# A change to a kernel

A Trainium2 kernel in raw Bass. Each change is traced through the code before it is run; then its result is given, and at the end why.

## The inputs

From the reference program:

~~~python
kernel_name = 'mk_prb_d4_jaxref_r8_b8c64a'
~~~

The reference program's inputs, by name, type and shape:

~~~text
L0_attn_x: float32 [16, 256, 128]
L0_attn_norm_weight: float32 [128]
L0_attn_Wk: float32 [64, 128]
L0_attn_Wv: float32 [128, 128]
L0_attn_Wq: float32 [64, 128]
L0_attn_eta: float32 [64]
L0_attn_Wout: float32 [128, 128]
L0_ffn_W1: float32 [512, 128]
L0_ffn_b1: float32 [512]
L0_ffn_W2: float32 [128, 512]
L0_ffn_b2: float32 [128]
L1_attn_norm_g: float32 [128]
L1_attn_norm_b: float32 [128]
L1_attn_qw: float32 [128, 128]
L1_attn_kw: float32 [128, 128]
L1_attn_vw: float32 [128, 128]
L1_attn_ow: float32 [128, 128]
L1_attn_ob: float32 [128]
L1_attn_ffn_norm_g: float32 [128]
L1_attn_ffn_norm_b: float32 [128]
L1_attn_w1: float32 [256, 128]
L1_attn_b1: float32 [256]
L1_attn_w2: float32 [128, 256]
L1_attn_b2: float32 [128]
L1_ffn_gate_w: float32 [128, 4]
L1_ffn_gate_b: float32 [4]
L1_ffn_dp_w1: float32 [128, 64]
L1_ffn_dp_b1: float32 [64]
L1_ffn_dp_w2: float32 [64, 1]
L1_ffn_dp_b2: float32 [1]
L1_ffn_ew1: float32 [4, 128, 256]
L1_ffn_eb1: float32 [4, 256]
L1_ffn_ew2: float32 [4, 256, 128]
L1_ffn_eb2: float32 [4, 128]
L2_attn_mem_W: float32 [128, 128]
L2_attn_mem_b: float32 [128]
L2_attn_P: float32 [10, 128]
L2_attn_Wi: float32 [128, 128]
L2_attn_bi: float32 [128]
L2_attn_Wl1: float32 [128, 128]
L2_attn_bl1: float32 [128]
L2_attn_Wl2: float32 [128, 128]
L2_attn_bl2: float32 [128]
L2_attn_Wo: float32 [128, 128]
L2_attn_bo: float32 [128]
L2_attn_fgate: float32 [1]
L2_attn_lrate: float32 [1]
L2_attn_Wg: float32 [128, 256]
L2_attn_bg: float32 [128]
L2_attn_W1: float32 [512, 128]
L2_attn_b1: float32 [512]
L2_attn_W2: float32 [128, 512]
L2_attn_b2: float32 [128]
L2_attn_g1: float32 [128]
L2_attn_be1: float32 [128]
L2_attn_g2: float32 [128]
L2_attn_be2: float32 [128]
L2_attn_g3: float32 [128]
L2_attn_be3: float32 [128]
L2_ffn_gate: float32 [128, 8]
L2_ffn_W1: float32 [8, 128, 512]
L2_ffn_b1: float32 [8, 512]
L2_ffn_W2: float32 [8, 512, 128]
L2_ffn_b2: float32 [8, 128]
L2_ffn_Ws1: float32 [128, 512]
L2_ffn_bs1: float32 [512]
L2_ffn_Ws2: float32 [512, 128]
L2_ffn_bs2: float32 [128]
L3_attn_w_qkv: float32 [384, 128]
L3_attn_b_qkv: float32 [384]
L3_attn_w_out: float32 [128, 128]
L3_attn_b_out: float32 [128]
L3_ffn_w1: float32 [8, 128, 512]
L3_ffn_b1: float32 [8, 512]
L3_ffn_w2: float32 [8, 512, 128]
L3_ffn_b2: float32 [8, 128]
L3_ffn_gate_w: float32 [128, 8]
L3_ffn_gate_b: float32 [8]
~~~

## The kernel

This version passes the check below. Parts that the changes do not touch are left out, as marked.

~~~python
import itertools
from collections import namedtuple
from contextlib import ExitStack
import numpy as np
import concourse.bass as bass
from concourse import mybir
ALU = mybir.AluOpType
ACT = mybir.ActivationFunctionType
F32 = mybir.dt.float32
I32 = mybir.dt.int32
BF16 = mybir.dt.bfloat16
AX = mybir.AxisListType.X
T = 4096
NB, S = 16, 256
# ... lines 15 to 106 left out
def program(nc, xT, early, wts, bia, con, m1, m2, m3, outT):
    with ExitStack() as ctx:
# ... lines 109 to 2170 left out
                    if i > 1:
                        e.wait_ge(*e3_o(i - 1))
                    x = e.value_load(EXI[0:1, i:i + 1], min_val=0, max_val=7)
                    e.matmul(o, ohT[:, i:i + 1].broadcast_to((128, 128)), W("b2r"), start=True, stop=False)
                    e.wait_ge(*e3_ra(3 * i + 3))
                    e.wait_ge(*e3_rv(i + 1))
                    for j in range(4):
                        p = e.matmul(o, TMP[:, 2 + i % 2, 128 * j:128 * j + 128], MW[:, bass.ds(x * 512 + (4096 + 128 * j), 128)],
                                     start=False, stop=(j == 3))
                    p.then_inc(e3_y.sem, 1)
        def e3_act(e):
            for s in range(NI + 1):
                if s < NI:
                    e.wait_ge(*e3_t(s + 1))
                    if s > 1:
                        e.wait_ge(*e3_h(s - 1))
                    act(e, TMP[:, 0, 128 * (s % 2):128 * (s % 2) + 128], PS[:, s % 2, 0:128], ACT.Copy).then_inc(e3_x.sem, 1)
                if s > 0:
                    i = s - 1
                    e.wait_ge(*e3_h(i + 1))
                    if i > 1:
                        e.wait_ge(*e3_y(i - 1))
                    for j in range(3):
                        act(e, TMP[:, 2 + i % 2, 128 * j:128 * j + 128], PS[:, 2 + i % 2, 128 * j:128 * j + 128], ACT.Relu,
                            bias=b1t[:, i, j:j + 1]).then_inc(e3_ra.sem, 1)
        def e3_dve(e):
            e.memset(BIG[1][:, 2048:4096], ONES).then_inc(e3_one.sem, 1)
            cp(e, IDB, K("ident"))
            for i in range(2):
                e.memset(TMP[:, 5 + 2 * i:7 + 2 * i, :], 0.0).then_inc(e3_zero.sem, 1)
            e.wait_ge(*e3_zero(2))
            for i in range(2):
                e.memset(V32[i][:, :, :, 8:9], 1.0)
            e.wait_ge(s_sx, 512)
            e.memset(BIG[5][:, 2048:4096], ONES).then_inc(e3_one.sem, 1)
            e.wait_ge(s_m3, 16)
            for s in range(NI + 2):
                if s < NI:
                    if s > 1:
                        e.wait_ge(*e3_h(s - 1))
                    x = e.value_load(EXI[0:1, s:s + 1], min_val=0, max_val=7)
                    e.tensor_copy(TMP[:, 1 + 3 * (s % 2), :], MW[:, bass.ds(x * 512, 512)]).then_inc(e3_w.sem, 1)
                if 0 < s <= NI:
                    i = s - 1
                    e.wait_ge(*e3_ra(3 * i + 3))
                    ts(e, TMP[:, 2 + i % 2, 384:512], PS[:, 2 + i % 2, 384:512], b1t[:, i, 3:4], 0.0, AD, MX).then_inc(e3_rv.sem, 1)
                if s > 1:
                    i = s - 2
                    e.wait_ge(*e3_y(i + 1))
                    cp(e, tile(i), PS[:, 4 + i % 2, 0:128]).then_inc(e3_o.sem, 1)
        d_pt = nc.dram_tensor("d_pt", (NB, 2, 3, 128, 256), BF16).ap()
        s_pw, s_mr = ([sem(f"d_{n_}{i}") for i in range(2)] for n_ in ("pw", "mr"))
        s_st, s_gy = ([sem(f"d_{n_}{i}") for i in range(4)] for n_ in ("st", "gy"))
        s_o = sem("d_o")
        at_parts, at_v, at_m3 = signals("gpsimd", 32, 16, 16)
        at_ms, at_mt, at_s, at_y, at_o = signals("tensor", 256, 16, 256, 128, 16)
        at_mx, at_t, at_rz, at_ct, at_x, at_one = signals("vector", 256, 32, 48, 16, 16, 1)
        at_ex, at_m3c = signals("scalar", 256, 16)
        QROW = (0, 0, 0, 1, 1, 2)
        KROW = (0, 1, 2, 0, 1, 0)
        def build_pool(e, gn, n):
            i = n % 2
            for j, src in ((0, QF3), (1, KF3)):
                x_ = src[:, n * S:(n + 1) * S]
                pq = PQ[i][j]
                if n > 1:
                    e.wait_ge(s_pw[i], 32 * (n // 2))
                cp(e, pq[:, 0, :], x_).then_inc(gv, 1); e.wait_ge(gv, gn.up())
                tt(e, RES, x_, pq[:, 0, :], SU).then_inc(gv, 1); e.wait_ge(gv, gn.up())
                cp(e, pq[:, 1, :], RES).then_inc(gv, 1); e.wait_ge(gv, gn.up())
                tt(e, RES, RES, pq[:, 1, :], SU).then_inc(gv, 1); e.wait_ge(gv, gn.up())
                cp(e, pq[:, 2, :], RES).then_inc(at_parts.sem, 1); e.wait_ge(*at_parts(2 * n + j + 1))
        def parts_sp(e, n):
            for j in range(2):
                e.wait_ge(*at_parts(2 * n + j + 1))
                e.dma_start(d_pt[n, j].rearrange("a p n -> p a n"), PQ[n % 2][j]).then_inc(s_pw[n % 2], 16)
        def set_sp(e, n):
            st_, r0 = qk_set(n), rows(n)
            e.wait_ge(s_pw[n % 2], 32 * (n // 2) + 32)
            if n < 2:
# ... lines 2251 to 2277 stand in the diff
            e.wait_ge(s_o, 16 * NB)
        def maxparts_pool(e, gn, n):
            i = n % 2
            e.wait_ge(*at_mx(16 * n + 16))
            ts(e, MX_[i], MX_[i], -1.0, None, MU).then_inc(gv, 1); e.wait_ge(gv, gn.up())
            if n > 1:
                e.wait_ge(*at_mt(n - 1))
            cp(e, MXB[i][:, :, 0, :], MX_[i]).then_inc(gv, 1); e.wait_ge(gv, gn.up())
            tt(e, MXR, MX_[i], MXB[i][:, :, 0, :], SU).then_inc(gv, 1); e.wait_ge(gv, gn.up())
            cp(e, MXB[i][:, :, 1, :], MXR).then_inc(gv, 1); e.wait_ge(gv, gn.up())
            tt(e, MXR, MXR, MXB[i][:, :, 1, :], SU).then_inc(gv, 1); e.wait_ge(gv, gn.up())
            cp(e, MXB[i][:, :, 2, :], MXR).then_inc(at_m3.sem, 1)
        def attend_pool(e, gn):
            for n in range(5):
                build_pool(e, gn, n)
            e.wait_ge(s_wy, 80)
            e.wait_ge(stage_end, 3 * 32)
            maxparts_pool(e, gn, 0)
            for n in range(NB):
                i = n % 2
                if n + 1 < NB:
                    maxparts_pool(e, gn, n + 1)
                if n > 1:
                    e.wait_ge(*at_y(8 * (n - 1)))
                cp(e, V32[i][:, :, :, 0:8], VF3[:, 2 * n:2 * n + 2, :].rearrange("p a (h d) -> p a h d", d=8)).then_inc(at_v.sem, 1)
                for k in (2 * n, 2 * n + 1):
                    e.indirect_dma_start(YG[:, k, :], None, d_ys,
                                         bass.IndirectOffsetOnAxis(ap=IXP[:, k:k + 1], axis=0)).then_inc(s_gy[n % 4], 16)
                if n + 5 < NB:
                    build_pool(e, gn, n + 5)
        def mbank(m):
            return (3, 4, 7)[m % 3]
        def score_pe(e, n, h):
            m = 16 * n + h
            qs, ks = qk_set(n)
            k48 = slice(rows(n), rows(n) + 48)
            if h == 0:
                e.wait_ge(s_st[n % 4], 192 * (n // 4) + 192)
            if m > 2:
                e.wait_ge(*at_mx(m - 2))
            for a_ in range(2):
                p = mm(e, PS[:, mbank(m), 256 * a_:256 * a_ + 256], qs[k48, head(h), 128 * a_:128 * a_ + 128], ks[k48, head(h), :])
            p.then_inc(at_ms.sem, 1)
        def maxrows_pe(e, n):
            e.wait_ge(*at_m3(n + 1))
            if n > 2:
                e.wait_ge(*at_x(n - 2))
            for a_ in range(2):
                p = mm(e, PS[0:48, 5, 128 * a_:128 * a_ + 128], MXB[n % 2][:, a_].rearrange("p k h -> p (k h)"), IDB)
            p.then_inc(at_mt.sem, 1)
        def weights_pe(e, n, h):
            g = 16 * n + h
            qs, ks = qk_set(n)
            k51 = slice(rows(n), rows(n) + 51)
            if h == 0:
                e.wait_ge(s_mr[n % 2], 16 * (n // 2) + 16)
            if g > 2:
                e.wait_ge(*at_ex(g - 2))
            for jh in range(2):
                p = mm(e, PS[:, g % 3, 256 * jh:256 * jh + 256], ks[k51, head(h), 128 * jh:128 * jh + 128], qs[k51, head(h), :])
            p.then_inc(at_s.sem, 1)
        def values_pe(e, u, jh):
            n, q = u // 4, u % 4
            if jh == 0:
                e.wait_ge(*at_ex(4 * u + 4))
                if q == 0:
                    e.wait_ge(*at_v(n + 1))
                if u > 1 and q % 2 == 0:
                    e.wait_ge(*at_t(u // 2))
            for r in range(4):
                p = mm(e, PS[32 * r:32 * r + 32, 6, 256 * (q % 2):256 * (q % 2) + 256],
                       V32[n % 2][:, jh, head(4 * q + r), :], PTT[(4 * u + r) % 10][:, jh, :], start=(jh == 0), stop=(jh == 1))
            p.then_inc(at_y.sem, 1)
        def out_pe(e, n):
            e.wait_ge(*at_ct(n + 1))
            if n + 2 < NB:
                e.wait_ge(*at_m3c(n + 3))
            if n:
                e.wait_ge(*at_x(n))
            mm(e, PS[:, 5, 0:256], W("w3o"), CT, start=True, stop=False)
            e.wait_ge(s_gy[n % 4], 32 * (n // 4) + 32)
            for a_ in range(2):
                p = mm(e, PS[:, 5, 128 * a_:128 * a_ + 128], YG[:, 2 * n + a_, :], K("ident"), start=False, stop=(a_ == 1))
            p.then_inc(at_o.sem, 1)
        def attend_pe(e):
            for h in range(16):
                score_pe(e, 0, h)
            for h in range(16):
                score_pe(e, 1, h)
                if h == 4:
                    maxrows_pe(e, 0)
            for g in range(16 * NB + 5):
                n, h = g // 16, g % 16
                if n < NB:
                    weights_pe(e, n, h)
                    if n + 2 < NB:
                        score_pe(e, n + 2, h)
                if g > 6 and g % 4 == 3:
                    values_pe(e, g // 4 - 1, 0)
                if g > 7 and g % 4 == 0:
                    values_pe(e, g // 4 - 2, 1)
                if n < NB:
                    if h == 5 and n + 1 < NB:
                        maxrows_pe(e, n + 1)
                    if h == 12 and n:
                        out_pe(e, n - 1)
            out_pe(e, NB - 1)
        def maxrows_act(e, n):
            i = n % 2
            e.wait_ge(*at_mt(n + 1))
# ... lines 2388 to 2393 stand in the diff
            for g in range(16 * NB):
                e.wait_ge(*at_s(g + 1))
                if g > 9:
                    e.wait_ge(*at_y(2 * ((g - 10) // 4) + 2))
                act(e, PTT[g % 10], PS[:, g % 3, :].rearrange("p (a n) -> p a n", a=2), ACT.Exp, scale=ISQ).then_inc(at_ex.sem, 1)
                if g % 16 == 6 and g // 16 + 1 < NB:
                    maxrows_act(e, g // 16 + 1)
        def maxima_dve(e, n, h):
            i, m = n % 2, 16 * n + h
            e.wait_ge(*at_ms(m + 1))
            red(e, MX_[i][:, :, head(h)], PS[:, mbank(m), :].rearrange("p (h n) -> p h n", h=2), MX).then_inc(at_mx.sem, 1)
        def turned_dve(e, n, hf):
            e.wait_ge(*at_y(8 * n + 4 * hf + 4))
            e.transpose(TMP[:, hf, :], PS[:, 6, :]).then_inc(at_t.sem, 1)
        def sums_dve(e, n, hf):
            e.wait_ge(*at_t(2 * n + hf + 1))
            e.reciprocal(ZR[:, 16 * hf:16 * hf + 16].rearrange("p (x b) -> p x b", x=2),
                         TMP[:, hf, :].rearrange("p (x b d) -> p x b d", x=2, d=32)[:, :, :, 8]).then_inc(at_rz.sem, 1)
        def normed_dve(e, n, hf):
            e.wait_ge(*at_rz(3 * n + hf + 1))
            p = tt(e, CX.rearrange("p (b x d) -> p x b d", x=4, d=8)[:, 2 * hf:2 * hf + 2],
                   TMP[:, hf, :].rearrange("p (x b d) -> p x b d", x=2, d=32)[:, :, :, 0:8],
                   ZR[:, 16 * hf:16 * hf + 16].rearrange("p (x b d) -> p x b d", x=2, d=1).broadcast_to((128, 2, 8, 8)), MU)
            if hf:
                p.then_inc(at_rz.sem, 1)
        def back_dve(e, n):
            e.wait_ge(*at_rz(3 * n + 3))
            if n:
                e.wait_ge(*at_o(n))
            e.transpose(CT, CX).then_inc(at_ct.sem, 1)
        def added_out_dve(e, n):
            c0 = n * S
            e.wait_ge(*at_o(n + 1))
            stt(e, X1_[:, c0:c0 + S], PS[:, 5, 0:256], B("bo3"), X1_[:, c0:c0 + S], AD, AD).then_inc(at_x.sem, 1)
        def attend_dve(e, dn):
            e.memset(MW[:, 6144:8192], ONES).then_inc(at_one.sem, 1)
            for n in range(2):
                for h in range(16):
                    maxima_dve(e, n, h)
            for n in range(NB):
                for h in range(16):
                    if n + 2 < NB:
                        maxima_dve(e, n + 2, h)
                    if h == 12:
                        turned_dve(e, n, 0)
                    if h == 13:
                        sums_dve(e, n, 0)
                    if h == 14:
                        normed_dve(e, n, 0)
                    if h == 4 and n:
                        turned_dve(e, n - 1, 1)
                    if h == 5 and n:
                        sums_dve(e, n - 1, 1)
                    if h == 6 and n:
                        normed_dve(e, n - 1, 1)
                    if h == 7 and n:
                        back_dve(e, n - 1)
                    if h == 14 and n:
                        added_out_dve(e, n - 1)
            turned_dve(e, NB - 1, 1)
            sums_dve(e, NB - 1, 1)
            normed_dve(e, NB - 1, 1)
            back_dve(e, NB - 1)
            added_out_dve(e, NB - 1)
        block = ctx.enter_context(nc.Block())
        def f1_(j):
            return W("f1", 128 * j, 128 * j + 128)
        def f2_(j):
            return W("f2", 128 * j, 128 * j + 128)
        @block.sync
        def _(e):
            loads(e)
            tables_sp(e)
            scan_sp(e)
            e.wait_ge(stage_end, 3 * 4)
            e.dma_start(WT[:, :], wts).then_inc(s_w, 16)
            e.wait_ge(stage_end, 3 * 12)
            e.dma_start(MW[:, :], m2).then_inc(s_m2, 16)
            e.wait_ge(stage_end, 3 * 15)
            topk_sp(e)
# ... lines 2474 to 2788 left out
~~~

## The check

Each version is built for the chip and then run in the instruction-level simulator with its race detector on. The run must end, and the outputs must be finite and agree with the reference within bounds. A version can fail by a data race, a semaphore race, a deadlock, NaN or inf, wrong values, a read of memory that it has not written, or a refusal by the build. The simulator fills memory that was never written with NaN and refuses most reads of bytes that still belong to an earlier tile.

## Change 1, to the kernel above

~~~diff
--- before.py
+++ after.py
@@ -2251,27 +2251,24 @@
                 e.wait_ge(*e3_one(2))
             if n == 4:
                 e.wait_ge(*at_one(1))
+                e.wait_ge(*at_ms(1))
             if n > 4:
                 e.wait_ge(*at_s(16 * (n - 4)))
             for j, parts in ((0, QROW), (1, KROW)):
                 for t, part in enumerate(parts):
                     e.dma_start(st_[j][r0 + 8 * t:r0 + 8 * t + 8], d_pt[n, j, part].rearrange("(h d) n -> d h n", d=8)).then_inc(s_st[n % 4], 16)
-        def maxrows_sp(e, n):
+        def maxrows_dma_act(e, n):
             e.wait_ge(*at_m3c(n + 1))
             e.dma_start(qk_set(n)[0][rows(n) + 48:rows(n) + 51], M3[n % 2][0:48, :]).then_inc(s_mr[n % 2], 16)
         def store_sp(e, n):
             e.wait_ge(*at_x(n + 1))
             e.dma_start(outT[:, n * S:(n + 1) * S], X1_[:, n * S:(n + 1) * S]).then_inc(s_o, 16)
         def attend_sp(e):
-            maxrows_sp(e, 0)
-            maxrows_sp(e, 1)
             for n in range(NB):
                 if n + 4 < NB:
                     set_sp(e, n + 4)
                 if n + 5 < NB:
                     parts_sp(e, n + 5)
-                if n + 2 < NB:
-                    maxrows_sp(e, n + 2)
                 if n:
                     store_sp(e, n - 1)
             store_sp(e, NB - 1)
@@ -2388,6 +2385,7 @@
             if n > 1:
                 e.wait_ge(s_mr[i], 16 * (n // 2))
             act(e, M3[i][0:48, :], PS[0:48, 5, 0:256], ACT.Copy).then_inc(at_m3c.sem, 1)
+            maxrows_dma_act(e, n)
         def attend_act(e):
             e.wait_ge(s_wy, 80)
             maxrows_act(e, 0)
~~~

### Trace

1. The diff, hunk by hunk.
- `set_sp`: for n == 4 only, adds `e.wait_ge(*at_ms(1))`.
- `maxrows_sp` becomes `maxrows_dma_act`; body unchanged (reads `M3[n % 2][0:48, :]`, writes rows 48..50 of set n's Q, raises `s_mr[n % 2]` by 16).
- `attend_sp`: three `maxrows_sp` calls go, with their `at_m3c` waits on SP.
- `maxrows_act`: ends by calling the DMA from the ACT queue.

2. Legality. The Trainium skill's DMA page lists plain DMAs from SP or ACT alike as HWDGE. The copy moves SBUF to SBUF in one dtype arrangement as before. The name is defined before `maxrows_act`, so nothing dangles in the printed lines.

3. M3 as source. Does the DMA read before the ACT copy has landed? `maxrows_dma_act` opens with `e.wait_ge(*at_m3c(n + 1))`, raised by `.then_inc(at_m3c.sem, 1)` on that copy. n=0 waits for 1, n=15 for 16. Overwrite of M3: n=2 first waits `s_mr[0]` ≥ 16, n=3 `s_mr[1]` ≥ 16, n=15 `s_mr[1]` ≥ 112, which is DMAs 1,3,...,13, seven of them. Each full count means the earlier read is over.

4. Counting on `s_mr`. Can DMA 2 lift `s_mr[0]` while PE still waits for 16? DMA 2 is issued at g=22, after ACT waited `at_s(23)`; PE passed its `s_mr[0]` wait before weights of batch 0. For n=15 the trip is g=230 with `at_s(231)`, beyond batch 13's wait. No ambiguity there.

5. Rows 48..50 as destination. SP program order used to place `maxrows_sp(n)` after `set_sp(n)`, whose `at_s(16 * (n - 4))` covers any former user up to n-5. On ACT, n=5 is reached at g=70 after `at_s(71)`, against a required 16; n=15 has 231 against 176. For n=0..4 the chain is ACT `at_mt(n + 1)`, then PE, which passed set n's `s_st` wait in `score_pe(n, 0)`, then the SP issue of set n behind its `e3_one` or `at_one` waits. The chain carries what queue order carried.

6. `s_st`, now that SP runs ahead. Set 4 raises `s_st[0]`, on which PE waits for 192 for set 0. Previously `maxrows_sp(0)` held SP beyond that wait. Could set 4's increments now meet it? `at_ms(1)` comes from score (0,0), issued only after PE passed `s_st[0]` ≥ 192, so set 4 starts afterwards. Set 5 uses `s_st[1]`: `at_s(16)` lies after all of score 1. Set 8 needs `at_s(64)`, after score 4's wait for 384. Set 15 needs `at_s(176)`; score 11 ran beside weights 9. Distinct phases throughout.

7. Set 4's slot. Is it written too early? The address from `qk_set(4)` is in left-out lines. Printed: `at_one(1)` follows `e3_dve`, whose last trip waits for `e3_y(NI)`, so the expert matmuls over `MW` are finished; `at_ms(1)` puts PE in attention. An alias with something living longer cannot be excluded from printed lines, nor does anything printed suggest it.

8. Deadlock. SP now waits on `at_ms(1)`, needing set 0, which must precede `attend_sp` since its loop starts at set 4; the old first wait, `at_m3c(1)`, already required score 0. ACT's new wait is on its own preceding copy, and its `s_mr` waits are on its own DMAs. SP at n=1: `at_s(16)` needs weights 0, `at_parts(13)` needs Pool's build 6, `at_x(1)` needs scores up to batch 3, all preloaded. At middle n, `at_x(n)` needs set n+2 only. No cycle appears.

9. Bank 5 and `s_pw`. `maxrows_pe(1)` overwrites bank 5 after weights (0,0) waited `s_mr[0]` ≥ 16, which still follows the ACT read through `at_m3c(1)`. `parts_sp(6)` still waits `at_parts(13)`, so Pool has passed `s_pw[0]` ≥ 96 first; `d_pt` is indexed per n.

10. Forecast. The riskiest new access is set 4's early DMA with its increments on `s_st[0]`; `at_ms(1)` closes it for the semaphore and `at_one(1)` for `MW`. The ACT DMA is closed by `at_m3c` and the `at_s` waits. A pass is expected, with the unseen slot of set 4 as the remaining doubt.

Verdict before the run: it passes the check (chance of passing: 86 in 100).

### Result

The version passed the check. It also gave the right result on a Trainium2 chip.

## Why change 1 passed

A near version failed with a semaphore race:

~~~text
SemaphoreRace: SP (I-277) increments semaphore 242:d_st0 from 192 to 208 and is not ordered after PE (I-10125)'s wait for it >= 192, which can be met by SP (I-196) (incremented it to 16), SP (I-197) (incremented it to 32), SP (I-198) (incremented it to 48), SP (I-199) (incremented it to 64), SP (I-200) (incremented it to 80), SP (I-201) (incremented it to 96), SP (I-202) (incremented it to 112), SP (I-203) (incremented it to 128), SP (I-204) (incremented it to 144), SP (I-205) (incremented it to 160), SP (I-206) (incremented it to 176), SP (I-207) (incremented it to 192) and also by SP (I-197) (incremented it to 32), SP (I-198) (incremented it to 48), SP (I-199) (incremented it to 64), SP (I [cut]
~~~

From that version to this one:

~~~diff
--- before.py
+++ after.py
@@ -2252,4 +2252,5 @@
             if n == 4:
                 e.wait_ge(*at_one(1))
+                e.wait_ge(*at_ms(1))
             if n > 4:
                 e.wait_ge(*at_s(16 * (n - 4)))
~~~

The easiest place to break was `s_st[0]`, which sets 0 and 4 share. PE's first score waits `e.wait_ge(s_st[n % 4], 192 * (n // 4) + 192)`, so 192 for set 0; set 4's first DMA raises the same semaphore from 192 to 208. Before the change `maxrows_sp(e, 0)` came first in `attend_sp`, ahead of set 4's DMAs, and its `at_m3c` wait came, through ACT's copy and `maxrows_pe`, after PE's wait. With those calls on ACT, that order is gone.

`e.wait_ge(*at_ms(1))` restores it: `at_ms` is raised by the matmuls of score (0,0), issued behind PE's wait. The near version differs by this line alone. Its message names SP's 192-to-208 increment on `d_st0`, not ordered after PE's wait for 192; likely these are set 4's first DMA and score (0,0), as the message gives ids, not code lines.

Later sets need no such line: `at_s(16 * (n - 4))` already lies behind the earlier `s_st` wait. The moved DMA keeps `at_m3c(n + 1)` before its read of `M3`. The deciding rule is that an increment which a `>=` wait did not count, but with which that wait can also be met in place of counted ones, must be ordered after that wait or after the increments that the wait counted; the message names the missing order after the wait.

The trace in hindsight. Step 6 decided it: it found that `maxrows_sp(0)` had held SP back and that `at_ms(1)` puts set 4 after PE's wait for 192, the pair the near version's message reports. Recounted: seven DMAs to 112 in step 3, g=22 and g=230 in step 4, 176 for set 15 in step 6, 96 in step 9. Step 7's slot of set 4 rests on left-out `qk_set`, and its order of `e3_dve` before `attend_dve` on left-out block lines; step 8's preloaded sets rest on left-out lines too. The passing run settles these doubts for the simulator, and the chip run separately gave the right result.

To carry over. When waits or DMAs leave an engine's queue, list each semaphore that later DMAs on that queue raise, and check that something still orders those increments after the earlier waits on the same semaphore, or after the increments that those waits counted.
